# Quantised self-attention and cross-attention decoder layer with gated feed-forward

A Trainium2 kernel in raw Bass, and a series of changes to it. Each change is traced through the code, then its result is given.

The kernel processes 128 sequences in 32 groups of four, and each iteration works on several groups at different stages. `JOBS` lists the matrix products and transposes of the 16 steps of an iteration; they alternate between the two PSUM tensors `L[0]` and `L[1]`, and attention runs beside them as duos through `scores`, `turn` and `pv`. The tensor engine posts `job_done` for each job, and the scalar and vector engines post `emptied[bank]` when they have read the result. GPSIMD normalises the probabilities, computes the layer-norm factors and adds biases, while `sp` loads `xin` and `xr` and stores `xb3`. In the iterations all ordering between engines comes from counted semaphores whose thresholds are computed from the iteration number.

## The inputs

The reference program's inputs, by name, type and shape:

~~~text
x: float32 [128, 128, 256]
ctx_1024: float32 [128, 128, 256]
L0_xattn_ln1_g: float32 [256]
L0_xattn_ln1_b: float32 [256]
L0_xattn_ln2_g: float32 [256]
L0_xattn_ln2_b: float32 [256]
L0_xattn_ln3_g: float32 [256]
L0_xattn_ln3_b: float32 [256]
L0_xattn_a1_wq: float32 [256, 256]
L0_xattn_a1_wk: float32 [256, 256]
L0_xattn_a1_wv: float32 [256, 256]
L0_xattn_a1_wo: float32 [256, 256]
L0_xattn_a1_bo: float32 [256]
L0_xattn_a2_wq: float32 [256, 256]
L0_xattn_a2_wk: float32 [256, 256]
L0_xattn_a2_wv: float32 [256, 256]
L0_xattn_a2_wo: float32 [256, 256]
L0_xattn_a2_bo: float32 [256]
L0_xattn_ff_w1: float32 [256, 2048]
L0_xattn_ff_b1: float32 [2048]
L0_xattn_ff_w2: float32 [1024, 256]
L0_xattn_ff_b2: float32 [256]
L0_xattn_d_q1: float32 [1]
L0_xattn_d_k1: float32 [1]
L0_xattn_d_v1: float32 [1]
L0_xattn_d_w1: float32 [1]
L0_xattn_d_q2: float32 [1]
L0_xattn_d_k2: float32 [1]
L0_xattn_d_v2: float32 [1]
L0_xattn_d_w2: float32 [1]
~~~

## The kernel

This version passes the check below.

~~~python
from contextlib import ExitStack
import concourse.bass as bass
from concourse import mybir
F32, F32R, BF16, F16 = mybir.dt.float32, mybir.dt.float32r, mybir.dt.bfloat16, mybir.dt.float16
I8, U8, U16, I32 = mybir.dt.int8, mybir.dt.uint8, mybir.dt.uint16, mybir.dt.int32
ALU = mybir.AluOpType
ACT = mybir.ActivationFunctionType
AX = mybir.AxisListType
P = 128
NB, D, H = 128, 256, 16
DH = D // H
C = D // P
GS = 4
TOK = GS * P
NG = NB // GS
FF = 4 * D
FB = FF // P
EPS = 1e-5
SCALE = DH ** -0.5
FP16_1024 = 0x6400
STEPS = 16
LOOP = 10
ACT_SUMS = (0, 1)
JOBS = [
    [("wo2", 2), ("ctxT", 0), ("ctxT", 1), ("k2", 0)],
    [("k2", 1)],
    [("wo2", 3), ("v2", 0)],
    [("v2", 1)],
    [("ln2T", 0), ("ln2T", 1), ("wo1", 0), ("q2", 0)],
    [("q2", 1), ("ln3T", 0), ("ln3T", 1)],
    [("wo1", 1), ("gate", 0), ("gate", 1)],
    [("up", 0), ("up", 1), ("ln1T", 0), ("ln1T", 1)],
    [("wo1", 2), ("q1", 0), ("q1", 1)],
    [("gate", 2), ("gate", 3), ("k1", 0)],
    [("up", 2), ("up", 3), ("wo1", 3)],
    [("gate", 4), ("gate", 5), ("k1", 1)],
    [("up", 4), ("up", 5), ("wo2", 0)],
    [("gate", 6), ("gate", 7), ("v1", 0)],
    [("up", 6), ("up", 7), ("wo2", 1), ("v1", 1)],
    [("down", 0), ("down", 1)],
]
def group_of(kind, arg):
    if kind in ("ln1T", "q1", "k1", "v1"):
        return 1
    if kind == "wo1":
        return 0
    if kind in ("ctxT", "k2", "v2", "ln2T", "q2"):
        return -1
    if kind == "wo2":
        return -1 if arg < 2 else -2
    return -2
class Iteration:
    def __init__(self, i, like):
        self.i, self.like = i, like
        self.jobs = {}
        for step in JOBS:
            for kind, arg in step:
                if 0 <= like + group_of(kind, arg) < NG:
                    self.jobs[kind, arg] = len(self.jobs)
    def has(self, offset):
        return 0 <= self.like + offset < NG
    def step_jobs(self, t):
        return [j for j in JOBS[t] if j in self.jobs]
    def jobs_before(self):
        first = min(self.like, 2)
        before = sum(len(Iteration(k, k).jobs) for k in range(-1, first))
        if self.like <= 2:
            return before
        full = len(Iteration(2, 2).jobs)
        if self.like < NG - 1:
            return (self.i - 2) * full + before
        return (NG - 3) * full + before + sum(len(Iteration(k, k).jobs) for k in range(NG - 1, self.like))
    def job(self, kind, arg):
        return self.jobs_before() + self.jobs[kind, arg]
    def bank(self, kind, arg):
        return self.jobs[kind, arg] % 2
    def has_duo(self, t):
        return self.has(0) if t < STEPS // 2 else self.has(-1)
    def duo(self, t):
        if self.like == 0:
            return t
        if self.like == NG:
            return STEPS * (NG - 1) + t
        return self.i * STEPS + (t - STEPS // 2)
    def earlier(self):
        return Iteration(self.i - 1, self.like - 1)
    def back(self, t):
        return (self, t) if t >= 0 else (self.earlier(), t + STEPS)
def build(nc, a, out):
    ctx = ExitStack()
    with ctx:
        def sb(name, shape, dt):
            return ctx.enter_context(nc.sbuf_tensor(name, shape, dt))
        def sem(name):
            return ctx.enter_context(nc.semaphore(name))
        def split(name, shape):
            return sb(name + "_hi", shape, F32R), sb(name + "_lo", shape, F32R)
        W = {k: split(k, [P, C, D]) for k in ("q1", "k1", "v1", "wo1", "q2", "k2", "v2", "wo2")}
        W["w1"] = split("w1", [P, C, 2 * FF])
        W["w2"] = split("w2", [P, FB, D])
        ln_g = sb("ln_g", [P, 3, C], F32)
        ln_b = sb("ln_b", [P, 3, C], F32)
        delta = sb("delta", [P, 8], F32)
        inv_delta = sb("inv_delta", [P, 8], F32)
        row_scale = sb("row_scale", [P, 6, C], F32)
        out_scale = sb("out_scale", [P, 2], F32)
        score_scale = sb("score_scale", [P, 2], F32)
        bias_row = sb("bias_row", [P, 3, D], F32)
        v1_bias = sb("v1_bias", [P, D], F32)
        qk_bias = sb("qk_bias", [P, 3, C], F32)
        ff_bias = sb("ff_bias", [P, 2 * FB], F32)
        half_parity = sb("half_parity", [P, 2], F32)
        ident_f = sb("ident_f", [P, P], F32)
        ident_b = sb("ident_b", [P, P], BF16)
        minus_1024 = sb("minus_1024", [P, P], BF16)
        minus_half = sb("minus_half", [P, GS], F32)
        xin = sb("xin", [P, GS, D], F32)
        xr = sb("xr", [P, GS, D], F32)
        xa = sb("xa", [P, GS, D], F32)
        xb2 = sb("xb2", [P, GS, D], F32)
        x2 = sb("x2", [P, GS, D], F32)
        xb3 = sb("xb3", [P, GS, D], F32)
        bn = sb("bn", [P, 3, GS, 6], F32)
        mv = sb("mv", [P, 3, GS, 2], F32)
        var_eps = sb("var_eps", [P, 3, GS], F32)
        rstd = sb("rstd", [P, 3, GS], F32)
        hq_hi, hq_lo = split("hq", [P, C, TOK])
        hf_hi, hf_lo = split("hf", [P, C, TOK])
        q8 = sb("q8", [P, 2, 2, TOK], I8)
        v8 = sb("v8", [P, 2, D], I8)
        qb = [sb(f"qb{s}", [P, C, TOK], BF16) for s in (1, 2)]
        km = [sb(f"km{s}", [P, C, 2, TOK], BF16) for s in (1, 2)]
        vp = [sb(f"vp{s}", [P, GS, 2, H // 2, 32], BF16) for s in (1, 2)]
        o_hi = sb("o_hi", [P, 2, C, P], F32R)
        o_lo = sb("o_lo", [P, 2, C, P], F32R)
        gelu = sb("gelu", [P, 2, TOK], F32)
        ytmp = sb("ytmp", [P, 2, TOK], F32)
        y_hi, y_lo = split("y", [P, FB, TOK])
        ex = sb("ex", [P, 2, 1024], F32)
        negmax = sb("negmax", [P, 2, 8], F32)
        shift = sb("shift", [P, 2, 8], F32)
        total = sb("total", [P, 2, 8], F32)
        inv_total = sb("inv_total", [P, 2, 8], F32)
        pn = sb("pn", [P, 2, 1024], U8)
        pt = sb("pt", [P, 2, 1024], U16)
        S = ctx.enter_context(nc.psum_tensor("S", [P, 4, 512], F32))
        pT = ctx.enter_context(nc.psum_tensor("pT", [P, 1024], BF16))
        O = ctx.enter_context(nc.psum_tensor("O", [P, 512], F32))
        L = [ctx.enter_context(nc.psum_tensor(f"L{b}", [P, 512], F32)) for b in range(2)]
        par_in = sem("par_in"); w_in = sem("w_in"); const_done = sem("const_done"); const_pool = sem("const_pool")
        par_done = sem("par_done"); w_raw_used = sem("w_raw_used"); w_step = sem("w_step")
        x_in = sem("x_in"); ctx_in = sem("ctx_in"); xr_in = sem("xr_in"); out_done = sem("out_done")
        job_done = sem("job_done")
        emptied = [sem(f"emptied{b}") for b in range(2)]
        scores_done = sem("scores_done"); turned = sem("turned"); pv_done = sem("pv_done")
        max_done = sem("max_done"); shift_done = sem("shift_done"); exp_done = sem("exp_done")
        total_done = sem("total_done"); inv_done = sem("inv_done"); norm_done = sem("norm_done")
        pt_done = sem("pt_done"); o_hi_done = sem("o_hi_done"); o_lo_done = sem("o_lo_done")
        hi_done = {k: sem(f"{k}_hi") for k in ("ctxT", "ln1T", "ln2T", "ln3T")}
        bn_done = [sem(f"bn_done{s}") for s in (1, 2, 3)]
        mv_done = [sem(f"mv_done{s}") for s in (1, 2, 3)]
        eps_done = [sem(f"eps_done{s}") for s in (1, 2, 3)]
        rstd_done = [sem(f"rstd_done{s}") for s in (1, 2, 3)]
        norm_x = [sem(f"norm_x{s}") for s in (1, 2, 3)]
        qk_cast = [sem(f"qk_cast{s}") for s in (1, 2)]
        v_cast = [sem(f"v_cast{s}") for s in (1, 2)]
        xb1_done = sem("xb1_done"); xb2_done = sem("xb2_done")
        xb3_done = sem("xb3_done")
        y_hi_done = sem("y_hi_done"); y_lo_done = sem("y_lo_done")
        pool_waited = sem("pool_waited"); dve_waited = sem("dve_waited"); sp_waited = sem("sp_waited")
        x_v = a["x"].rearrange("(g b) s d -> g s b d", b=GS)
        ctx_v = a["ctx_1024"].rearrange("(g b) s d -> g s b d", b=GS)
        out_v = out.rearrange("(g b) s d -> g s b d", b=GS)
        def of_group(view, g):
            if isinstance(g, int):
                return view[g]
            return view[bass.ds(g, 1)].rearrange("o s b d -> (o s) b d")
        def wait(eng, s, value):
            if not isinstance(value, int) or value > 0:
                eng.wait_ge(s, value)
        def run(eng, body):
            for i in (-1, 0, 1):
                body(Iteration(i, i))
            with eng.Fori(2, NG - 1) as i:
                body(Iteration(i, LOOP))
            for i in (NG - 1, NG, NG + 1):
                body(Iteration(i, i))
        def half_before(it):
            if it.like == LOOP:
                return (it.i - 2) * (len(it.jobs) // 2) + Iteration(2, 2).jobs_before() // 2
            return it.jobs_before() // 2
        def wait_emptied(eng, it, kind, arg):
            eng.wait_ge(emptied[it.bank(kind, arg)], half_before(it) + it.jobs[kind, arg] // 2 + 1)
        def wait_bank(eng, it, kind, arg):
            wait(eng, emptied[it.bank(kind, arg)], half_before(it) + it.jobs[kind, arg] // 2)
        def wait_all_before(eng, it):
            for b in range(2):
                wait(eng, emptied[b], half_before(it))
        def wait_x2(eng, it):
            wait_emptied(eng, it, "wo2", 2)
            wait_emptied(eng, it, "wo2", 3)
        def unit(it, t):
            if it.like == 0:
                return t // 2
            if it.like == NG:
                return (STEPS * (NG - 1) + t) // 2
            return it.i * (STEPS // 2) + (t - STEPS // 2) // 2
        def wo_unit(it, kind, s):
            if kind == "wo1":
                return it, 2 * s
            return (it, 8 + 2 * s) if s < 2 else (it.earlier(), 8 + 2 * s)
        def cast_order(kind, arg):
            return {"q1": 0, "k1": 2, "k2": 0, "q2": 2}[kind] + arg
        block = ctx.enter_context(nc.Block())
        stage = ex[:, :, :].rearrange("p r n -> p (r n)")
        w_dram = {
            "q1": "a1_wq", "k1": "a1_wk", "v1": "a1_wv", "wo1": "a1_wo",
            "q2": "a2_wq", "k2": "a2_wk", "v2": "a2_wv", "wo2": "a2_wo",
        }
        PIECES = [["q1", "k1", "v1", "wo1"], ["q2", "k2", "v2", "wo2"], ["w1", 0], ["w1", 1], ["w2"]]
        @block.sync
        def _(sp):
            sp.sem_inc(out_done, 16)
            with nc.allow_non_contiguous_dma(reason="small parameters, once"):
                for s in range(3):
                    sp.dma_start(ln_g[:, s, :], a[f"ln{s + 1}_g"].rearrange("(c p) -> p c", p=P)).then_inc(par_in, 16)
                    sp.dma_start(ln_b[:, s, :], a[f"ln{s + 1}_b"].rearrange("(c p) -> p c", p=P)).then_inc(par_in, 16)
                for n, k in enumerate(("q1", "k1", "v1", "w1", "q2", "k2", "v2", "w2")):
                    sp.dma_start(delta[:, n:n + 1], a[f"d_{k}"].rearrange("(o n) -> o n", o=1).to_broadcast([P, 1])).then_inc(par_in, 16)
                for n, k in enumerate(("a1_bo", "a2_bo", "ff_b2")):
                    sp.dma_start(bias_row[:, n, :], a[k].rearrange("(o n) -> o n", o=1).to_broadcast([P, D])).then_inc(par_in, 16)
                sp.dma_start(ff_bias[:, :], a["ff_b1"].rearrange("(m p) -> p m", p=P)).then_inc(par_in, 16)
            for n, piece in enumerate(PIECES):
                wait(sp, w_step, n)
                if piece[0] == "w1":
                    sp.dma_start(stage, a["ff_w1"][piece[1] * P:(piece[1] + 1) * P, :]).then_inc(w_in, 64)
                elif piece[0] == "w2":
                    sp.dma_start(stage.rearrange("p (f n) -> p f n", f=FB),
                                 a["ff_w2"].rearrange("(f p) n -> p f n", p=P)).then_inc(w_in, 64)
                else:
                    for j, k in enumerate(piece):
                        sp.dma_start(stage[:, j * C * D:(j + 1) * C * D].rearrange("p (c n) -> p c n", c=C),
                                     a[w_dram[k]].rearrange("(c p) n -> p c n", p=P)).then_inc(w_in, 16)
            def body(it):
                i = it.i
                if it.has(1):
                    wait(sp, job_done, it.job("ctxT", 1) + 1 if it.has(-1) else it.jobs_before())
                    sp.sem_inc(sp_waited, 1)
                    sp.dma_start(xin[:, :, :], of_group(x_v, i + 1)).then_inc(x_in, 16)
                if it.has(0):
                    wait(sp, job_done, it.job("ln1T", 1) + 1 if it.has(1) else it.job("ctxT", 1) + 1)
                    sp.sem_inc(sp_waited, 1)
                    sp.dma_start(xin[:, :, :], of_group(ctx_v, i)).then_inc(ctx_in, 16)
                if it.has(1):
                    if it.has(0):
                        wait_emptied(sp, it, "wo1", 3)
                        sp.sem_inc(sp_waited, 1)
                        wait_emptied(sp, it, "wo1", 2)
                    sp.sem_inc(sp_waited, 1)
                    sp.dma_start(xr[:, :, :], of_group(x_v, i + 1)).then_inc(xr_in, 16)
                if it.has(-2):
                    for s in range(2):
                        wait_emptied(sp, it, "down", s)
                        sp.sem_inc(sp_waited, 1)
                        sp.dma_start(of_group(out_v, i - 2)[:, 2 * s:2 * s + 2, :],
                                     xb3[:, 2 * s:2 * s + 2, :]).then_inc(out_done, 16)
            run(sp, body)
            sp.wait_ge(out_done, NG * 2 * 16 + 16)
        @block.tensor
        def _(pe):
            bias_wide = gelu[:, 0, 0:C * P].rearrange("p (c n) -> p c n", c=C)
            pe.wait_ge(par_done, 1)
            for n, piece in enumerate(PIECES):
                pe.wait_ge(w_in, 64 * (n + 1))
                if piece[0] == "q1":
                    for j in range(2):
                        for m in range(C):
                            for c in range(C):
                                pe.matmul(L[0][:, j * C + m:j * C + m + 1],
                                          stage[:, (j * C + c) * D + m * P:(j * C + c) * D + (m + 1) * P],
                                          ln_b[:, 0, c:c + 1], start=c == 0, stop=c == C - 1)
                    for c in range(C):
                        last = pe.matmul(L[1][:, 0:D], bias_wide[:, c, :], stage[:, (2 * C + c) * D:(2 * C + c + 1) * D],
                                         start=c == 0, stop=c == C - 1)
                elif piece[0] == "q2":
                    for m in range(C):
                        for c in range(C):
                            last = pe.matmul(L[0][:, 2 * C + m:2 * C + m + 1], stage[:, c * D + m * P:c * D + (m + 1) * P],
                                             ln_b[:, 1, c:c + 1], start=c == 0, stop=c == C - 1)
                elif piece[0] == "w1":
                    c = piece[1]
                    for m in range(2 * FB):
                        last = pe.matmul(O[:, c * 2 * FB + m:c * 2 * FB + m + 1], stage[:, m * P:(m + 1) * P],
                                         ln_b[:, 2, c:c + 1], start=True, stop=True)
                else:
                    continue
                last.then_inc(w_raw_used, 1)
            pe.wait_ge(w_step, len(PIECES))
            def transposes(it, kind, c, src):
                for s in range(GS):
                    last = pe.transpose(L[it.bank(kind, c)][:, s * P:(s + 1) * P], src[:, s, c * P:(c + 1) * P], ident_f[:, :])
                last.then_inc(job_done, 1)
            def three_passes(dst, w, h, blocks, start_free=True):
                n = 0
                for c in range(blocks):
                    for x, y in ((0, 0), (0, 1), (1, 0)):
                        last = pe.matmul(dst, w(x, c), h(y, c), start=n == 0, stop=n == 3 * blocks - 1)
                        n += 1
                return last
            def feature_job(it, kind, arg, w, m, h):
                three_passes(L[it.bank(kind, arg)][:, :], lambda x, c: W[w][x][:, c, m * P:(m + 1) * P],
                             lambda y, c: h[y][:, c, :], C).then_inc(job_done, 1)
            def token_job(it, kind, arg, w, h, blocks):
                for s in range(2):
                    tok = slice((2 * arg + s) * P, (2 * arg + s + 1) * P)
                    last = three_passes(L[it.bank(kind, arg)][:, s * D:(s + 1) * D], lambda x, c: h[x][:, c, tok],
                                        lambda y, c: W[w][y][:, c, :], blocks)
                last.then_inc(job_done, 1)
            hq, hf, yy = (hq_hi, hq_lo), (hf_hi, hf_lo), (y_hi, y_lo)
            def wait_transposed(it, kind, arg, source):
                for c in range(C):
                    if it.bank(source, c) != it.bank(kind, arg):
                        wait_emptied(pe, it, source, c)
            def job(it, kind, arg):
                i = it.i
                wait_bank(pe, it, kind, arg)
                if kind == "ctxT":
                    pe.wait_ge(ctx_in, (i - 1) * 16 + 16)
                    transposes(it, kind, arg, xin)
                elif kind == "ln1T":
                    pe.wait_ge(norm_x[0], i + 2)
                    transposes(it, kind, arg, xin)
                elif kind == "ln2T":
                    pe.wait_ge(norm_x[1], i)
                    transposes(it, kind, arg, xa)
                elif kind == "ln3T":
                    pe.wait_ge(norm_x[2], i - 1)
                    transposes(it, kind, arg, x2)
                elif kind in ("q1", "k1", "q2", "k2"):
                    wait_transposed(it, kind, arg, {"q1": "ln1T", "k1": "ln1T", "q2": "ln2T", "k2": "ctxT"}[kind])
                    feature_job(it, kind, arg, kind, arg, hq)
                elif kind in ("v1", "v2"):
                    wait_transposed(it, kind, arg, {"v1": "ln1T", "v2": "ctxT"}[kind])
                    token_job(it, kind, arg, kind, hq, C)
                elif kind in ("gate", "up"):
                    wait_transposed(it, kind, arg, "ln3T")
                    feature_job(it, kind, arg, "w1", arg + (FB if kind == "gate" else 0), hf)
                elif kind == "down":
                    pe.wait_ge(y_hi_done, (i - 1) * FB)
                    pe.wait_ge(y_lo_done, (i - 1) * FB)
                    token_job(it, kind, arg, "w2", yy, FB)
                else:
                    src, step = wo_unit(it, kind, arg)
                    pe.wait_ge(o_lo_done, unit(src, step) + 1)
                    r = (step // 2) % 2
                    three_passes(L[it.bank(kind, arg)][:, 0:D], lambda x, c: (o_hi, o_lo)[x][:, r, c, :],
                                 lambda y, c: W[kind][y][:, c, :], C).then_inc(job_done, 1)
            def scores(it, t):
                n, att, s, hf_ = it.duo(t), t // 8, t // 2 % GS, t % 2
                wait(pe, exp_done, (n - 1) * 2)
                pe.wait_ge(qk_cast[att], (it.i - att + 1) * 4)
                for q in range(2):
                    p = 2 * hf_ + q
                    rows = slice(32 * p, 32 * p + 32)
                    for c in range(C):
                        last = pe.matmul(S[:, p, c * 256:(c + 1) * 256].rearrange("p (h k) -> p h k", h=2),
                                         qb[att][rows, c, s * P:(s + 1) * P], km[att][rows, c, :, s * P:(s + 1) * P],
                                         start=True, stop=True)
                last.then_inc(scores_done, 1)
            def turn(it, t):
                n, r = it.duo(t), t % 2
                pe.wait_ge(norm_done, n + 1)
                wait(pe, pt_done, n)
                pair = pn[:, r, :].bitcast(BF16)
                for m in range(4):
                    last = pe.transpose(pT[:, m * P:(m + 1) * P], pair[:, m * P:(m + 1) * P], ident_b[:, :])
                last.then_inc(turned, 1)
            def pv(it, t):
                n, att, s, hf_, r = it.duo(t), t // 8, t // 2 % GS, t % 2, t % 2
                if hf_ == 0:
                    wait(pe, o_lo_done, unit(it, t))
                    pe.wait_ge(v_cast[att], (it.i - att + 1) * 2)
                    for c in range(C):
                        for par in range(2):
                            pe.matmul(O[:, c * P:(c + 1) * P], vp[att][:, s, par, 4 * c:4 * c + 4, :].rearrange("p a n -> p (a n)"),
                                      minus_1024[:, :], start=(c, par) == (0, 0), stop=False, skip_group_check=True)
                pe.wait_ge(pt_done, n + 1)
                ptf = pt[:, r, :].bitcast(F16)
                for q in range(2):
                    p = 2 * hf_ + q
                    for c in range(C):
                        for par in range(2):
                            col = par * 512 + (2 * q + c) * P
                            last = pe.matmul(O[32 * p:32 * p + 32, c * P:(c + 1) * P],
                                             vp[att][:, s, par, 4 * c + p, :], ptf[:, col:col + P],
                                             start=False, stop=True, skip_group_check=True)
                last.then_inc(pv_done, 1)
            def body(it):
                for t in range(STEPS):
                    if it.has_duo(t):
                        scores(it, t)
                    b, bt = it.back(t - 2)
                    if b.has_duo(bt):
                        turn(b, bt)
                    for kind, arg in it.step_jobs(t):
                        job(it, kind, arg)
                    if b.has_duo(bt):
                        pv(b, bt)
            run(pe, body)
        @block.scalar
        def _(act):
            scale_reg = [act.alloc_register(f"score_scale{s}") for s in (1, 2)]
            act.wait_ge(par_done, 1)
            for s in range(2):
                act.reg_load(scale_reg[s], score_scale[0:1, s:s + 1].bitcast(I32))
            def exps(it, t, q):
                n, r, att = it.duo(t), t % 2, t // 8
                if q == 0:
                    act.wait_ge(shift_done, n + 1)
                    wait(act, norm_done, n - 1)
                for h in range(4 * q, 4 * q + 4):
                    kw = {"accum_out": total[:, r, h:h + 1]} if q >= 2 - ACT_SUMS[r] else {}
                    last = act.activation(ex[:, r, h * P:(h + 1) * P], S[:, 2 * r + q, (h % 4) * P:(h % 4 + 1) * P],
                                          ACT.Exp, bias=shift[:, r, h:h + 1], scale=scale_reg[att], **kw)
                last.then_inc(exp_done, 1)
            def o_out(it, t):
                act.wait_ge(pv_done, it.duo(t) + 1)
                act.activation(o_hi[:, t // 2 % 2, :, :].rearrange("p c n -> p (c n)"), O[:, 0:C * P],
                               ACT.Copy).then_inc(o_hi_done, 1)
            def job(it, kind, arg):
                i, bank = it.i, it.bank(kind, arg)
                if kind in ("ctxT", "ln1T", "ln2T", "ln3T"):
                    act.wait_ge(job_done, it.job(kind, arg) + 1)
                    dst = hf_hi if kind == "ln3T" else hq_hi
                    act.activation(dst[:, arg, :], L[bank][:, :], ACT.Copy).then_inc(hi_done[kind], 1)
                elif kind in ("q1", "k1", "q2", "k2"):
                    st = int(kind[1]) - 1
                    g = i + group_of(kind, arg)
                    k = cast_order(kind, arg)
                    act.wait_ge(job_done, it.job(kind, arg) + 1)
                    wait(act, qk_cast[st], g * 4 + k - 1)
                    col = {"q1": 0, "k1": 1, "q2": 2}.get(kind)
                    bias = 0.0 if col is None else qk_bias[:, col, arg:arg + 1]
                    act.activation(q8[:, st, k % 2, :], L[bank][:, :], ACT.Identity, bias=bias).then_inc(emptied[bank], 1)
                elif kind == "gate":
                    act.wait_ge(job_done, it.job(kind, arg) + 1)
                    if arg < 2:
                        wait_all_before(act, it)
                    else:
                        wait_emptied(act, it, "up", arg - 2)
                    act.activation(gelu[:, arg % 2, :], L[bank][:, :], ACT.Gelu,
                                   bias=ff_bias[:, FB + arg:FB + arg + 1]).then_inc(emptied[bank], 1)
            def body(it):
                for t in range(STEPS):
                    jobs = it.step_jobs(t)
                    for n in range(max(len(jobs), 2)):
                        if n < 2 and it.has_duo(t):
                            exps(it, t, n)
                        if n < len(jobs):
                            job(it, *jobs[n])
                    b, bt = it.back(t - 2)
                    if bt % 2 and b.has_duo(bt):
                        o_out(b, bt)
            run(act, body)
        @block.vector
        def _(dve):
            done = [0]
            def chain(ins):
                ins.then_inc(const_done, 1)
                done[0] += 1
                dve.wait_ge(const_done, done[0])
            chain(dve.memset(half_parity[:, 0:1], 0.0))
            chain(dve.memset(half_parity[:, 1:2], 1.0))
            for p in range(4):
                chain(dve.memset(half_parity[32 * p:32 * p + DH, 0:1], 1.0))
                chain(dve.memset(half_parity[32 * p:32 * p + DH, 1:2], 0.0))
            chain(dve.memset(minus_1024[:, :], -1024.0))
            chain(dve.memset(minus_half[:, :], -0.5))
            for s in range(2):
                chain(dve.memset(vp[s][:, :, :, :, :], 0.0))
            dve.wait_ge(par_in, 16 * 18)
            bias_wide = gelu[:, 0, 0:C * P].rearrange("p (c n) -> p c n", c=C)
            chain(dve.tensor_copy(bias_wide, ln_b[:, 0, :].unsqueeze(2).to_broadcast([P, C, P])))
            chain(dve.reciprocal(inv_delta[:, :], delta[:, :]))
            for n, (stg, d) in enumerate(((0, 0), (0, 1), (0, 2), (1, 4))):
                chain(dve.tensor_scalar(row_scale[:, n, :], ln_g[:, stg, :], inv_delta[:, d:d + 1], None, ALU.mult))
            for n, d in ((4, 5), (5, 6)):
                chain(dve.tensor_copy(row_scale[:, n, :], inv_delta[:, d:d + 1].to_broadcast([P, C])))
            for s in range(2):
                chain(dve.tensor_tensor(out_scale[:, s:s + 1], delta[:, 4 * s + 3:4 * s + 4], delta[:, 4 * s + 2:4 * s + 3], ALU.mult))
                chain(dve.tensor_scalar(score_scale[:, s:s + 1], delta[:, 4 * s:4 * s + 1], delta[:, 4 * s + 1:4 * s + 2], SCALE,
                                        ALU.mult, ALU.mult))
            dve.wait_ge(const_pool, 2)
            dve.tensor_copy(ident_b[:, :], ident_f[:, :]).then_inc(par_done, 1)
            def split_weight(name, src, sel, scale):
                hi, lo = W[name]
                for c, col in scale:
                    last = dve.tensor_scalar(src[:, c], src[:, c], col, None, ALU.mult)
                if scale:
                    chain(last)
                chain(dve.tensor_copy(sel(hi), src))
                return dve.tensor_tensor(sel(lo), src, sel(hi).bitcast(F32), ALU.subtract)
            used = 0
            for n, piece in enumerate(PIECES):
                dve.wait_ge(w_in, 64 * (n + 1))
                if piece[0] != "w2":
                    used += 1
                    dve.wait_ge(w_raw_used, used)
                if n == 0:
                    chain(dve.tensor_scalar(v1_bias[:, :], L[1][:, 0:D], inv_delta[:, 2:3], None, ALU.mult))
                    for j in range(2):
                        chain(dve.tensor_scalar(qk_bias[:, j, :], L[0][:, j * C:(j + 1) * C], inv_delta[:, j:j + 1], None, ALU.mult))
                if n == 1:
                    chain(dve.tensor_scalar(qk_bias[:, 2, :], L[0][:, 2 * C:3 * C], inv_delta[:, 4:5], None, ALU.mult))
                if n == 3:
                    for c in range(C):
                        chain(dve.tensor_tensor(ff_bias[:, :], O[:, c * 2 * FB:(c + 1) * 2 * FB], ff_bias[:, :], ALU.add))
                if piece[0] == "w1":
                    c = piece[1]
                    last = split_weight("w1", stage.rearrange("p (c n) -> p c n", c=1), lambda x: x[:, c:c + 1, :],
                                 [(0, ln_g[:, 2, c:c + 1])])
                elif piece[0] == "w2":
                    last = split_weight("w2", stage.rearrange("p (f n) -> p f n", f=FB), lambda x: x[:, :, :], [])
                else:
                    for j, k in enumerate(piece):
                        src = stage[:, j * C * D:(j + 1) * C * D].rearrange("p (c n) -> p c n", c=C)
                        if k[0] == "w":
                            cols = [(c, out_scale[:, n:n + 1]) for c in range(C)]
                        else:
                            rs = ("q1", "k1", "v1", "q2", "k2", "v2").index(k)
                            cols = [(c, row_scale[:, rs, c:c + 1]) for c in range(C)]
                        last = split_weight(k, src, lambda x: x[:, :, :], cols)
                last.then_inc(w_step, 1)
                dve.wait_ge(w_step, n + 1)
            def heads(ap):
                return ap.rearrange("p (h k) -> p h k", k=P)
            def row_max(it, t):
                n, r = it.duo(t), t % 2
                dve.wait_ge(scores_done, n + 1)
                wait(dve, exp_done, (n - 1) * 2)
                dve.tensor_reduce(negmax[:, r, :], heads(S[:, 2 * r:2 * r + 2, :].rearrange("p a n -> p (a n)")), AX.X, ALU.max,
                                  negate=True).then_inc(max_done, 1)
                dve.wait_ge(max_done, n + 1)
                dve.tensor_scalar(shift[:, r, :], negmax[:, r, :], score_scale[:, t // 8:t // 8 + 1], None,
                                  ALU.mult).then_inc(shift_done, 1)
            def row_sum(it, t):
                n, r = it.duo(t), t % 2
                dve.wait_ge(exp_done, (n + 1) * 2)
                m = 8 - 4 * ACT_SUMS[r]
                dve.tensor_reduce(total[:, r, 0:m], heads(ex[:, r, 0:m * P]), AX.X, ALU.add).then_inc(total_done, 1)
                dve.wait_ge(total_done, n + 1)
                wait(dve, norm_done, n - 1)
                dve.reciprocal(inv_total[:, r, :], total[:, r, :]).then_inc(inv_done, 1)
            def unpack(it, t):
                n, r = it.duo(t), t % 2
                dve.wait_ge(turned, n + 1)
                wait(dve, pv_done, n - 1)
                pairs = pT[:, 0:512].bitcast(U16)
                dve.tensor_scalar(pt[:, r, 0:512], pairs, 255, FP16_1024, ALU.bitwise_and, ALU.bitwise_or)
                dve.tensor_scalar(pt[:, r, 512:1024], pairs, 8, FP16_1024, ALU.logical_shift_right,
                                  ALU.bitwise_or).then_inc(pt_done, 1)
            def o_out(it, t):
                r = t // 2 % 2
                dve.wait_ge(o_hi_done, unit(it, t) + 1)
                flat = lambda x: x[:, r, :, :].rearrange("p c n -> p (c n)")
                dve.tensor_tensor(flat(o_lo), O[:, 0:C * P], flat(o_hi).bitcast(F32), ALU.subtract).then_inc(o_lo_done, 1)
            def job(it, kind, arg):
                i, bank = it.i, it.bank(kind, arg)
                g = i + group_of(kind, arg)
                if kind in ("ctxT", "ln1T", "ln2T", "ln3T"):
                    dve.wait_ge(job_done, it.job(kind, arg) + 1)
                    dve.wait_ge(hi_done[kind], g * C + arg + 1)
                    hi, lo = (hf_hi, hf_lo) if kind == "ln3T" else (hq_hi, hq_lo)
                    dve.tensor_tensor(lo[:, arg, :], L[bank][:, :], hi[:, arg, :].bitcast(F32),
                                      ALU.subtract).then_inc(emptied[bank], 1)
                elif kind in ("q1", "k1", "q2", "k2"):
                    st = int(kind[1]) - 1
                    k = cast_order(kind, arg)
                    wait_emptied(dve, it, kind, arg)
                    last_scores(it, st)
                    src = q8[:, st, k % 2, :]
                    if kind[0] == "q":
                        dve.tensor_copy(qb[st][:, arg, :], src).then_inc(qk_cast[st], 1)
                    else:
                        dve.tensor_scalar(km[st][:, arg, 0, :], src, half_parity[:, 0:1], None, ALU.mult)
                        dve.tensor_scalar(km[st][:, arg, 1, :], src, half_parity[:, 1:2], None,
                                          ALU.mult).then_inc(qk_cast[st], 1)
                elif kind in ("v1", "v2"):
                    st = int(kind[1]) - 1
                    dve.wait_ge(job_done, it.job(kind, arg) + 1)
                    wait(dve, v_cast[0], v_casts(it, st, arg, 0))
                    wait(dve, v_cast[1], v_casts(it, st, arg, 1))
                    src = L[bank][:, :].rearrange("p (s n) -> p s n", s=2)
                    if st == 0:
                        dve.tensor_tensor(v8[:, :, :], src, v1_bias[:, :].unsqueeze(1).to_broadcast([P, 2, D]),
                                          ALU.add).then_inc(emptied[bank], 1)
                    else:
                        dve.tensor_copy(v8[:, :, :], src).then_inc(emptied[bank], 1)
                    wait_emptied(dve, it, kind, arg)
                    last_products(it, st)
                    for par in range(2):
                        v_in = v8[:, :, :].rearrange("p s (a h d) -> p s a h d", h=2, d=DH)[:, :, :, par, :]
                        v_out = vp[st][:, 2 * arg:2 * arg + 2, par, :, par * DH:(par + 1) * DH]
                        last = dve.tensor_copy(v_out, v_in)
                    last.then_inc(v_cast[st], 1)
                elif kind == "wo1":
                    dve.wait_ge(job_done, it.job(kind, arg) + 1)
                    dve.wait_ge(xb1_done, g + 1)
                    dve.tensor_tensor(xa[:, arg, :], L[bank][:, 0:D], xr[:, arg, :], ALU.add).then_inc(emptied[bank], 1)
                elif kind == "wo2":
                    dve.wait_ge(job_done, it.job(kind, arg) + 1)
                    dve.wait_ge(xb2_done, g + 1)
                    dve.tensor_tensor(x2[:, arg, :], L[bank][:, 0:D], xb2[:, arg, :], ALU.add).then_inc(emptied[bank], 1)
                elif kind == "up":
                    dve.wait_ge(job_done, it.job(kind, arg) + 1)
                    wait_emptied(dve, it, "gate", arg)
                    if arg >= 2:
                        dve.wait_ge(y_lo_done, g * FB + arg - 1)
                    dve.scalar_tensor_tensor(out=ytmp[:, arg % 2, :], in0=L[bank][:, :], scalar=ff_bias[:, arg:arg + 1],
                                             in1=gelu[:, arg % 2, :], op0=ALU.add, op1=ALU.mult).then_inc(emptied[bank], 1)
                    wait_emptied(dve, it, kind, arg)
                    dve.tensor_copy(y_hi[:, arg, :], ytmp[:, arg % 2, :]).then_inc(y_hi_done, 1)
                elif kind == "down":
                    dve.wait_ge(job_done, it.job(kind, arg) + 1)
                    dve.wait_ge(xb3_done, g + 1)
                    dst = xb3[:, 2 * arg:2 * arg + 2, :].rearrange("p s n -> p (s n)")
                    dve.tensor_tensor(dst, L[bank][:, :], dst, ALU.add).then_inc(emptied[bank], 1)
            def v_casts(it, st, arg, other):
                if other == st:
                    return (it.i + (1 if st == 0 else -1)) * 2 + arg
                if st == 0:
                    return it.i * 2 if it.has(-1) else 0
                return (it.i + 1) * 2 if it.has(0) else NG * 2
            def last_scores(it, st):
                if st == 0 and it.has(0):
                    dve.wait_ge(scores_done, it.duo(7) + 1)
                if st == 1 and it.earlier().has(-1):
                    dve.wait_ge(scores_done, it.earlier().duo(15) + 1)
            def last_products(it, st):
                if st == 0 and it.has(0):
                    dve.wait_ge(pv_done, it.duo(7) + 1)
                if st == 1 and it.earlier().has(-1):
                    dve.wait_ge(pv_done, it.earlier().duo(15) + 1)
            def ln_stats(it, st, x, g):
                for s in range(GS):
                    last = dve.bn_stats(bn[:, st, s, :], x[:, s, :])
                last.then_inc(bn_done[st], 1)
                dve.wait_ge(bn_done[st], g + 1)
                dve.sem_inc(dve_waited, 1)
                for s in range(GS):
                    last = dve.bn_aggr(mv[:, st, s, :], bn[:, st, s, :])
                last.then_inc(mv_done[st], 1)
            def ln_norm(it, st, x, g):
                dve.wait_ge(rstd_done[st], g + 1)
                for s in range(GS):
                    last = dve.tensor_scalar(x[:, s, :], x[:, s, :], mv[:, st, s, 0:1], rstd[:, st, s:s + 1],
                                             ALU.subtract, ALU.mult)
                last.then_inc(norm_x[st], 1)
            def layer_norms(it, t):
                i = it.i
                if t == 1 and it.has(-1):
                    wait_all_before(dve, it)
                    ln_stats(it, 1, xa, i - 1)
                if t == 3 and it.has(-1):
                    dve.wait_ge(xb2_done, i)
                    ln_norm(it, 1, xa, i - 1)
                if t == 3 and it.has(-2):
                    wait_x2(dve, it)
                    ln_stats(it, 2, x2, i - 2)
                if t == 4 and it.has(-2):
                    dve.wait_ge(xb3_done, i - 1)
                    ln_norm(it, 2, x2, i - 2)
                if t == 5 and it.has(1):
                    dve.wait_ge(x_in, (i + 2) * 16)
                    ln_stats(it, 0, xin, i + 1)
                if t == 6 and it.has(1):
                    ln_norm(it, 0, xin, i + 1)
            def body(it):
                for t in range(STEPS):
                    b1, t1 = it.back(t - 1)
                    b2, t2 = it.back(t - 2)
                    work = []
                    if it.has_duo(t):
                        row_max(it, t)
                    jobs = it.step_jobs(t)
                    layer_norms(it, t)
                    if jobs:
                        job(it, *jobs[0])
                    if b1.has_duo(t1):
                        row_sum(b1, t1)
                    for j in jobs[1:2]:
                        job(it, *j)
                    if b2.has_duo(t2):
                        unpack(b2, t2)
                    for j in jobs[2:]:
                        job(it, *j)
                    if t2 % 2 and b2.has_duo(t2):
                        o_out(b2, t2)
            run(dve, body)
        @block.gpsimd
        def _(pool):
            pool.memset(ident_f[:, :], 0.0).then_inc(const_pool, 1)
            pool.wait_ge(const_pool, 1)
            pool.affine_select(out=ident_f[:, :], in_=ident_f[:, :], compare_op=ALU.not_equal, fill=1.0, base=0,
                               pattern=[[-1, P]], channel_multiplier=1).then_inc(const_pool, 1)
            pool.wait_ge(par_done, 1)
            def normalise(it, t):
                n, r, att = it.duo(t), t % 2, t // 8
                pool.wait_ge(inv_done, n + 1)
                wait(pool, turned, n - 1)
                pool.sem_inc(pool_waited, 1)
                view = pn[:, r, :].rearrange("p (m k h) -> p m h k", m=4, h=2)
                for h in range(8):
                    last = pool.tensor_scalar(view[:, h // 2, h % 2, :], ex[:, r, h * P:(h + 1) * P],
                                              inv_total[:, r, h:h + 1], inv_delta[:, 4 * att + 3:4 * att + 4],
                                              ALU.mult, ALU.mult)
                last.then_inc(norm_done, 1)
            def ln_rstd(it, st, g):
                pool.wait_ge(mv_done[st], g + 1)
                pool.sem_inc(pool_waited, 1)
                pool.tensor_scalar(var_eps[:, st, :], mv[:, st, :, 1], EPS, None, ALU.add).then_inc(eps_done[st], 1)
                pool.wait_ge(eps_done[st], g + 1)
                pool.tensor_tensor(rstd[:, st, :], var_eps[:, st, :], minus_half[:, :], ALU.pow).then_inc(rstd_done[st], 1)
            def with_bias(dst, src, n):
                return pool.tensor_tensor(dst[:, :, :], src[:, :, :], bias_row[:, n, :].unsqueeze(1).to_broadcast([P, GS, D]),
                                          ALU.add)
            def body(it):
                i = it.i
                for t in range(STEPS):
                    b1, t1 = it.back(t - 1)
                    if t == 0 and it.has(0):
                        pool.wait_ge(xr_in, (i + 1) * 16)
                        with_bias(xr, xr, 0).then_inc(xb1_done, 1)
                    if t == 1 and it.has(-1):
                        ln_rstd(it, 1, i - 1)
                    if t == 3 and it.has(-1):
                        if it.has(-2):
                            wait_x2(pool, it)
                        else:
                            wait_all_before(pool, it)
                        with_bias(xb2, xa, 1).then_inc(xb2_done, 1)
                    if t == 3 and it.has(-2):
                        ln_rstd(it, 2, i - 2)
                        wait_x2(pool, it)
                        pool.wait_ge(out_done, (i - 2) * 32 + 16)
                        with_bias(xb3, x2, 2).then_inc(xb3_done, 1)
                    if t == 5 and it.has(1):
                        ln_rstd(it, 0, i + 1)
                    if b1.has_duo(t1):
                        normalise(b1, t1)
                    for kind, arg in it.step_jobs(t):
                        if kind == "up":
                            g = i - 2
                            pool.wait_ge(y_hi_done, g * FB + arg + 1)
                            pool.tensor_tensor(y_lo[:, arg, :], ytmp[:, arg % 2, :], y_hi[:, arg, :].bitcast(F32),
                                               ALU.subtract).then_inc(y_lo_done, 1)
            run(pool, body)
_INS = ["x", "ctx_1024", "ln1_g", "ln1_b", "ln2_g", "ln2_b", "ln3_g", "ln3_b", "a1_wq", "a1_wk", "a1_wv", "a1_wo", "a1_bo",
        "a2_wq", "a2_wk", "a2_wv", "a2_wo", "a2_bo", "ff_w1", "ff_b1", "ff_w2", "ff_b2",
        "d_q1", "d_k1", "d_v1", "d_w1", "d_q2", "d_k2", "d_v2", "d_w2"]
def kernel(**inputs):
    import numpy as np
    import concourse.bacc as bacc
    from concourse.bass_utils import run_bass_kernel_spmd
    nc = bacc.Bacc("TRN2", target_bir_lowering=False, num_devices=1)
    arrays, aps = {}, {}
    for name in _INS:
        full = name if name in ("x", "ctx_1024") else "L0_xattn_" + name
        arr = np.ascontiguousarray(inputs[full])
        arrays["in_" + name] = arr
        aps[name] = nc.dram_tensor("in_" + name, arr.shape, mybir.dt.from_np(arr.dtype), kind="ExternalInput").ap()
    out = nc.dram_tensor("out", (NB, P, D), F32, kind="ExternalOutput").ap()
    build(nc, aps, out)
    return run_bass_kernel_spmd(nc, [arrays], core_ids=[0]).results[0]["out"]
~~~

## The check

Each version is built for the chip and then run in the instruction-level simulator with its race detector on. The run must end, and the outputs must be finite and agree with the reference within bounds. A version can fail by a data race (a PSUM bank conflict among them), a semaphore race, a deadlock, NaN or inf, wrong values, a read of memory that it has not written, or a refusal by the build. The simulator fills memory that was never written with NaN and refuses most reads of bytes that still belong to an earlier tile.

## Change 1, to the kernel above

~~~diff
--- before.py
+++ after.py
@@ -220,7 +220,6 @@
         PIECES = [["q1", "k1", "v1", "wo1"], ["q2", "k2", "v2", "wo2"], ["w1", 0], ["w1", 1], ["w2"]]
         @block.sync
         def _(sp):
-            sp.sem_inc(out_done, 16)
             with nc.allow_non_contiguous_dma(reason="small parameters, once"):
                 for s in range(3):
                     sp.dma_start(ln_g[:, s, :], a[f"ln{s + 1}_g"].rearrange("(c p) -> p c", p=P)).then_inc(par_in, 16)
@@ -249,23 +248,19 @@
                     sp.dma_start(xin[:, :, :], of_group(x_v, i + 1)).then_inc(x_in, 16)
                 if it.has(0):
                     wait(sp, job_done, it.job("ln1T", 1) + 1 if it.has(1) else it.job("ctxT", 1) + 1)
-                    sp.sem_inc(sp_waited, 1)
                     sp.dma_start(xin[:, :, :], of_group(ctx_v, i)).then_inc(ctx_in, 16)
                 if it.has(1):
                     if it.has(0):
                         wait_emptied(sp, it, "wo1", 3)
-                        sp.sem_inc(sp_waited, 1)
                         wait_emptied(sp, it, "wo1", 2)
-                    sp.sem_inc(sp_waited, 1)
                     sp.dma_start(xr[:, :, :], of_group(x_v, i + 1)).then_inc(xr_in, 16)
                 if it.has(-2):
                     for s in range(2):
                         wait_emptied(sp, it, "down", s)
-                        sp.sem_inc(sp_waited, 1)
                         sp.dma_start(of_group(out_v, i - 2)[:, 2 * s:2 * s + 2, :],
                                      xb3[:, 2 * s:2 * s + 2, :]).then_inc(out_done, 16)
             run(sp, body)
-            sp.wait_ge(out_done, NG * 2 * 16 + 16)
+            sp.wait_ge(out_done, NG * 2 * 16)
         @block.tensor
         def _(pe):
             bias_wide = gelu[:, 0, 0:C * P].rearrange("p (c n) -> p c n", c=C)
@@ -717,6 +712,7 @@
                 last.then_inc(norm_done, 1)
             def ln_rstd(it, st, g):
                 pool.wait_ge(mv_done[st], g + 1)
+                wait(pool, norm_x[st], g)
                 pool.sem_inc(pool_waited, 1)
                 pool.tensor_scalar(var_eps[:, st, :], mv[:, st, :, 1], EPS, None, ALU.add).then_inc(eps_done[st], 1)
                 pool.wait_ge(eps_done[st], g + 1)
@@ -742,7 +738,7 @@
                     if t == 3 and it.has(-2):
                         ln_rstd(it, 2, i - 2)
                         wait_x2(pool, it)
-                        pool.wait_ge(out_done, (i - 2) * 32 + 16)
+                        wait(pool, out_done, (i - 2) * 32)
                         with_bias(xb3, x2, 2).then_inc(xb3_done, 1)
                     if t == 5 and it.has(1):
                         ln_rstd(it, 0, i + 1)
~~~

The change drops the opening 16 on `out_done` and the offsets matching it, removes four `sp_waited` increments, and adds a `norm_x[st]` wait to `ln_rstd`. Two things are to be checked: whether the new `out_done` thresholds cover every store that reads `xb3` before it is rewritten, and whether each `dma_start` on `sp` still starts only after all the waits before it.

Iterations 2 to 33 each issue two stores that post 16 apiece, so `out_done` gains 32 per group and 32 × 32 = 1024 in all. `wait(pool, out_done, (i - 2) * 32)` asks for both stores of every group before `i - 2`. The stores of group `i - 2` cannot fill that count early: they follow the `down` adds, which need the `xb3_done` posted by the `with_bias` behind this wait. The closing `NG * 2 * 16` is 1024, the whole total.

No engine waits on `sp_waited`, so its increments ordered nothing. The Trainium skill's page "DMA: Bandwidth & Descriptors" states that a semaphore wait is taken on the issuing sequencer before dispatch. Each `dma_start` therefore still follows the waits printed above it: `job_done` for `xin`, `wo1` 3 and 2 for `xr`, and `down` for `xb3`.

The added `norm_x[st]` wait asks for `ln_norm` of groups 0 to g - 1. `dve` runs those before the `ln_stats` whose `mv_done` is awaited one line earlier, so it can always be met.

Verdict: it passes the check.

Result: the version passed the check.

## Change 2, on top of change 1

~~~diff
--- before.py
+++ after.py
@@ -248,15 +248,19 @@
                     sp.dma_start(xin[:, :, :], of_group(x_v, i + 1)).then_inc(x_in, 16)
                 if it.has(0):
                     wait(sp, job_done, it.job("ln1T", 1) + 1 if it.has(1) else it.job("ctxT", 1) + 1)
+                    sp.sem_inc(sp_waited, 1)
                     sp.dma_start(xin[:, :, :], of_group(ctx_v, i)).then_inc(ctx_in, 16)
                 if it.has(1):
                     if it.has(0):
                         wait_emptied(sp, it, "wo1", 3)
+                        sp.sem_inc(sp_waited, 1)
                         wait_emptied(sp, it, "wo1", 2)
+                    sp.sem_inc(sp_waited, 1)
                     sp.dma_start(xr[:, :, :], of_group(x_v, i + 1)).then_inc(xr_in, 16)
                 if it.has(-2):
                     for s in range(2):
                         wait_emptied(sp, it, "down", s)
+                        sp.sem_inc(sp_waited, 1)
                         sp.dma_start(of_group(out_v, i - 2)[:, 2 * s:2 * s + 2, :],
                                      xb3[:, 2 * s:2 * s + 2, :]).then_inc(out_done, 16)
             run(sp, body)
@@ -312,10 +316,6 @@
                                         lambda y, c: W[w][y][:, c, :], blocks)
                 last.then_inc(job_done, 1)
             hq, hf, yy = (hq_hi, hq_lo), (hf_hi, hf_lo), (y_hi, y_lo)
-            def wait_transposed(it, kind, arg, source):
-                for c in range(C):
-                    if it.bank(source, c) != it.bank(kind, arg):
-                        wait_emptied(pe, it, source, c)
             def job(it, kind, arg):
                 i = it.i
                 wait_bank(pe, it, kind, arg)
@@ -332,13 +332,16 @@
                     pe.wait_ge(norm_x[2], i - 1)
                     transposes(it, kind, arg, x2)
                 elif kind in ("q1", "k1", "q2", "k2"):
-                    wait_transposed(it, kind, arg, {"q1": "ln1T", "k1": "ln1T", "q2": "ln2T", "k2": "ctxT"}[kind])
+                    wait_emptied(pe, it, {"q1": "ln1T", "k1": "ln1T", "q2": "ln2T", "k2": "ctxT"}[kind], 0)
+                    wait_emptied(pe, it, {"q1": "ln1T", "k1": "ln1T", "q2": "ln2T", "k2": "ctxT"}[kind], 1)
                     feature_job(it, kind, arg, kind, arg, hq)
                 elif kind in ("v1", "v2"):
-                    wait_transposed(it, kind, arg, {"v1": "ln1T", "v2": "ctxT"}[kind])
+                    wait_emptied(pe, it, {"v1": "ln1T", "v2": "ctxT"}[kind], 0)
+                    wait_emptied(pe, it, {"v1": "ln1T", "v2": "ctxT"}[kind], 1)
                     token_job(it, kind, arg, kind, hq, C)
                 elif kind in ("gate", "up"):
-                    wait_transposed(it, kind, arg, "ln3T")
+                    wait_emptied(pe, it, "ln3T", 0)
+                    wait_emptied(pe, it, "ln3T", 1)
                     feature_job(it, kind, arg, "w1", arg + (FB if kind == "gate" else 0), hf)
                 elif kind == "down":
                     pe.wait_ge(y_hi_done, (i - 1) * FB)
~~~

The change restores the `sp_waited` increments and replaces `wait_transposed` with unconditional `wait_emptied` calls on both transposed blocks of the source. Two things are to be checked: whether each `emptied` count now awaited can be reached before the waiting `pe` job itself runs, and whether both blocks of `hq` or `hf`, high and low parts, are written before the matmuls read them.

`wait_emptied` asks for `half_before(it)` plus index // 2 + 1, and `wait_bank` for `half_before(it)` plus index // 2. A source block in the same bank as the job has an index at least two smaller, so the newly added wait never exceeds the `wait_bank` just passed. In a full iteration `("q1", 0)` is job 23 and asks bank 1 for 11 past `half_before(it)`; `("ln1T", 1)` is job 21 and also asks for 10 + 1 = 11. The wait on the other bank was there before, so no count is asked for that the job did not already need.

For each block `act` writes the high part and posts `hi_done`. `dve` waits for `g * C + arg + 1`, and its subtraction writes the low part and posts `emptied`. Two such posts cover all four pieces of `hq` or `hf`.

The next overwrite starts only after `job_done` of a later transpose on `pe`. By the Trainium skill's page "TensorE: Matmul & The Clock Gate" matmuls complete in program order, so the readers have finished by then.

Verdict: it passes the check.

Result: the version passed the check.

## Change 3, on top of change 1

~~~diff
--- before.py
+++ after.py
@@ -248,15 +248,19 @@
                     sp.dma_start(xin[:, :, :], of_group(x_v, i + 1)).then_inc(x_in, 16)
                 if it.has(0):
                     wait(sp, job_done, it.job("ln1T", 1) + 1 if it.has(1) else it.job("ctxT", 1) + 1)
+                    sp.sem_inc(sp_waited, 1)
                     sp.dma_start(xin[:, :, :], of_group(ctx_v, i)).then_inc(ctx_in, 16)
                 if it.has(1):
                     if it.has(0):
                         wait_emptied(sp, it, "wo1", 3)
+                        sp.sem_inc(sp_waited, 1)
                         wait_emptied(sp, it, "wo1", 2)
+                    sp.sem_inc(sp_waited, 1)
                     sp.dma_start(xr[:, :, :], of_group(x_v, i + 1)).then_inc(xr_in, 16)
                 if it.has(-2):
                     for s in range(2):
                         wait_emptied(sp, it, "down", s)
+                        sp.sem_inc(sp_waited, 1)
                         sp.dma_start(of_group(out_v, i - 2)[:, 2 * s:2 * s + 2, :],
                                      xb3[:, 2 * s:2 * s + 2, :]).then_inc(out_done, 16)
             run(sp, body)
@@ -625,7 +629,7 @@
                     return (it.i + (1 if st == 0 else -1)) * 2 + arg
                 if st == 0:
                     return it.i * 2 if it.has(-1) else 0
-                return (it.i + 1) * 2 if it.has(0) else NG * 2
+                return (it.i + 1) * 2
             def last_scores(it, st):
                 if st == 0 and it.has(0):
                     dve.wait_ge(scores_done, it.duo(7) + 1)
~~~

The change restores four `sp_waited` increments and makes `v_casts` return `(it.i + 1) * 2` for the second attention without a case for the end. Two things are to be checked: whether each `dma_start` on `sp` follows the waits that protect its buffers, and whether `v_cast[0]` gets as many increments as every `v2` job waits for, including iteration `NG`.

`sp` is one instruction stream, and every restored `sp.sem_inc(sp_waited, 1)` stands between a wait and a later line of that stream. No engine waits on `sp_waited`. The loads of `xin` still follow `job_done`, the load of `xr` still follows `wo1` 3 and 2, and each store still follows its `down`, so this place holds.

`v1` posts `v_cast[0]` twice per group, in iterations -1 to 30, which makes 64 for `NG` = 32. `it.has(0)` is false in iteration 32, where the version it starts from returned `NG * 2` = 64. The expression now gives 33 × 2 = 66, and `v2` still has group 31 to do there.

`dve` stops on that wait for `("v2", 0)`, job 6 of the iteration, and so never posts `emptied[0]` for it. `pe` finishes job 7 and parks in `wait_bank` for `("ln2T", 0)`, job 8, also bank 0. `act` awaits that transpose's `job_done`, `pool` awaits `mv_done[2]` from a later point of `dve`, and `sp` awaits `down`. Only `v1` could raise the count, and none remains, so the circle is closed.

Verdict: it deadlocks.

Result: the version deadlocked.

~~~text
DeadlockException: Deadlock detected!
simulate(): machine quiescent with 7 timeline(s) still parked — deadlock:
  The program has branches, so an instruction said to be still to come may never run.
  Core 0: DVE is stuck at I-6754 (EventSemaphore, just before kernel.py:597): v_cast1 (Sem147) is 64 and must be >= 66. Everything found on this core that adds to it has run; DVE I-6270 (TensorCopy, kernel.py:603) is the last in program order.
  Core 0: ACT is stuck at I-4730 (Activation, kernel.py:434): job_done (Sem111) is 1424 and must be >= 1425. PE I-3060 (Matmult, kernel.py:300) would add 1, but comes 4 instructions after I-3056, where PE is stuck; 47 more instructions would add to it.
[cut]
~~~

## Change 4, on top of change 1

~~~diff
--- before.py
+++ after.py
@@ -248,15 +248,19 @@
                     sp.dma_start(xin[:, :, :], of_group(x_v, i + 1)).then_inc(x_in, 16)
                 if it.has(0):
                     wait(sp, job_done, it.job("ln1T", 1) + 1 if it.has(1) else it.job("ctxT", 1) + 1)
+                    sp.sem_inc(sp_waited, 1)
                     sp.dma_start(xin[:, :, :], of_group(ctx_v, i)).then_inc(ctx_in, 16)
                 if it.has(1):
                     if it.has(0):
                         wait_emptied(sp, it, "wo1", 3)
+                        sp.sem_inc(sp_waited, 1)
                         wait_emptied(sp, it, "wo1", 2)
+                    sp.sem_inc(sp_waited, 1)
                     sp.dma_start(xr[:, :, :], of_group(x_v, i + 1)).then_inc(xr_in, 16)
                 if it.has(-2):
                     for s in range(2):
                         wait_emptied(sp, it, "down", s)
+                        sp.sem_inc(sp_waited, 1)
                         sp.dma_start(of_group(out_v, i - 2)[:, 2 * s:2 * s + 2, :],
                                      xb3[:, 2 * s:2 * s + 2, :]).then_inc(out_done, 16)
             run(sp, body)
@@ -703,8 +707,8 @@
                 n, r, att = it.duo(t), t % 2, t // 8
                 pool.wait_ge(inv_done, n + 1)
                 wait(pool, turned, n - 1)
-                pool.sem_inc(pool_waited, 1)
                 view = pn[:, r, :].rearrange("p (m k h) -> p m h k", m=4, h=2)
+                pool.wait_ge(par_done, 1)
                 for h in range(8):
                     last = pool.tensor_scalar(view[:, h // 2, h % 2, :], ex[:, r, h * P:(h + 1) * P],
                                               inv_total[:, r, h:h + 1], inv_delta[:, 4 * att + 3:4 * att + 4],
@@ -713,7 +717,7 @@
             def ln_rstd(it, st, g):
                 pool.wait_ge(mv_done[st], g + 1)
                 wait(pool, norm_x[st], g)
-                pool.sem_inc(pool_waited, 1)
+                pool.wait_ge(par_done, 1)
                 pool.tensor_scalar(var_eps[:, st, :], mv[:, st, :, 1], EPS, None, ALU.add).then_inc(eps_done[st], 1)
                 pool.wait_ge(eps_done[st], g + 1)
                 pool.tensor_tensor(rstd[:, st, :], var_eps[:, st, :], minus_half[:, :], ALU.pow).then_inc(rstd_done[st], 1)
@@ -730,10 +734,9 @@
                     if t == 1 and it.has(-1):
                         ln_rstd(it, 1, i - 1)
                     if t == 3 and it.has(-1):
+                        wait_all_before(pool, it)
                         if it.has(-2):
                             wait_x2(pool, it)
-                        else:
-                            wait_all_before(pool, it)
                         with_bias(xb2, xa, 1).then_inc(xb2_done, 1)
                     if t == 3 and it.has(-2):
                         ln_rstd(it, 2, i - 2)
~~~

The change restores the `sp_waited` increments, puts `par_done` waits where `pool_waited` was incremented, and calls `wait_all_before` on `pool` whenever `xb2` is written. Two things are to be checked: whether `normalise` and `ln_rstd` remain ordered after all their waits without the `pool_waited` increments, and whether the `emptied` counts in `wait_all_before` are reachable before `xb2_done` is posted.

`pool_waited` is incremented and never awaited, and `par_done` reached 1 before `pool` entered its loop, so both kinds of line pass at once. In `normalise` the wait for `inv_done` at n + 1 covers `inv_total`, and through the `exp_done` wait in `row_sum` also `ex` of duo n. The wait for `turned` at n - 1 means that duo n - 2 has left the same `pn` slot. Both stand ahead of the eight `tensor_scalar` calls. In `ln_rstd` the waits on `mv_done[st]` and `norm_x[st]` likewise stand ahead of `var_eps`.

`wait_all_before` asks each bank for `half_before(it)`. Where `it.has(-2)` holds, `wait_x2` asks for more: `("wo2", 2)` is job 0, one past that count in bank 0, and `("wo2", 3)` is job 5, three past it in bank 1. The new call adds nothing there, and in iteration 1 it was made already.

The jobs of earlier iterations need `xb2_done`, `xb3_done` and `y_lo_done` only for groups that `pool` served one iteration or more before. All counts are reachable, and `xb2_done` follows.

Verdict: it passes the check.

Result: the version passed the check.

## Change 5, to the kernel above

~~~diff
--- before.py
+++ after.py
@@ -30,14 +30,14 @@
     [("q2", 1), ("ln3T", 0), ("ln3T", 1)],
     [("wo1", 1), ("gate", 0), ("gate", 1)],
     [("up", 0), ("up", 1), ("ln1T", 0), ("ln1T", 1)],
-    [("wo1", 2), ("q1", 0), ("q1", 1)],
-    [("gate", 2), ("gate", 3), ("k1", 0)],
-    [("up", 2), ("up", 3), ("wo1", 3)],
-    [("gate", 4), ("gate", 5), ("k1", 1)],
-    [("up", 4), ("up", 5), ("wo2", 0)],
-    [("gate", 6), ("gate", 7), ("v1", 0)],
-    [("up", 6), ("up", 7), ("wo2", 1), ("v1", 1)],
-    [("down", 0), ("down", 1)],
+    [("wo1", 2), ("gate", 2), ("gate", 3)],
+    [("up", 2), ("up", 3), ("q1", 0)],
+    [("wo1", 3), ("gate", 4), ("gate", 5)],
+    [("up", 4), ("up", 5), ("q1", 1), ("k1", 0)],
+    [("wo2", 0), ("gate", 6), ("gate", 7)],
+    [("up", 6), ("up", 7), ("k1", 1)],
+    [("wo2", 1), ("v1", 0), ("v1", 1), ("down", 0)],
+    [("down", 1), ("down", 2), ("down", 3)],
 ]
 def group_of(kind, arg):
     if kind in ("ln1T", "q1", "k1", "v1"):
@@ -84,6 +84,8 @@
         return self.i * STEPS + (t - STEPS // 2)
     def earlier(self):
         return Iteration(self.i - 1, self.like - 1)
+    def ahead(self, t):
+        return (self, t) if t < STEPS else (Iteration(self.i + 1, self.like + 1), t - STEPS)
     def back(self, t):
         return (self, t) if t >= 0 else (self.earlier(), t + STEPS)
 def build(nc, a, out):
@@ -260,7 +262,9 @@
                     sp.dma_start(xr[:, :, :], of_group(x_v, i + 1)).then_inc(xr_in, 16)
                 if it.has(-2):
                     for s in range(2):
-                        wait_emptied(sp, it, "down", s)
+                        wait_emptied(sp, it, "down", 2 * s)
+                        sp.sem_inc(sp_waited, 1)
+                        wait_emptied(sp, it, "down", 2 * s + 1)
                         sp.sem_inc(sp_waited, 1)
                         sp.dma_start(of_group(out_v, i - 2)[:, 2 * s:2 * s + 2, :],
                                      xb3[:, 2 * s:2 * s + 2, :]).then_inc(out_done, 16)
@@ -348,7 +352,9 @@
                 elif kind == "down":
                     pe.wait_ge(y_hi_done, (i - 1) * FB)
                     pe.wait_ge(y_lo_done, (i - 1) * FB)
-                    token_job(it, kind, arg, "w2", yy, FB)
+                    tok = slice(arg * P, (arg + 1) * P)
+                    three_passes(L[it.bank(kind, arg)][:, 0:D], lambda x, c: yy[x][:, c, tok],
+                                 lambda y, c: W["w2"][y][:, c, :], FB).then_inc(job_done, 1)
                 else:
                     src, step = wo_unit(it, kind, arg)
                     pe.wait_ge(o_lo_done, unit(src, step) + 1)
@@ -453,11 +459,14 @@
             def body(it):
                 for t in range(STEPS):
                     jobs = it.step_jobs(t)
-                    for n in range(max(len(jobs), 2)):
-                        if n < 2 and it.has_duo(t):
-                            exps(it, t, n)
-                        if n < len(jobs):
-                            job(it, *jobs[n])
+                    early = 1 if jobs and jobs[0][0] != "gate" else 0
+                    for j in jobs[:early]:
+                        job(it, *j)
+                    if it.has_duo(t):
+                        exps(it, t, 0)
+                        exps(it, t, 1)
+                    for j in jobs[early:]:
+                        job(it, *j)
                     b, bt = it.back(t - 2)
                     if bt % 2 and b.has_duo(bt):
                         o_out(b, bt)
@@ -623,8 +632,7 @@
                 elif kind == "down":
                     dve.wait_ge(job_done, it.job(kind, arg) + 1)
                     dve.wait_ge(xb3_done, g + 1)
-                    dst = xb3[:, 2 * arg:2 * arg + 2, :].rearrange("p s n -> p (s n)")
-                    dve.tensor_tensor(dst, L[bank][:, :], dst, ALU.add).then_inc(emptied[bank], 1)
+                    dve.tensor_tensor(xb3[:, arg, :], L[bank][:, 0:D], xb3[:, arg, :], ALU.add).then_inc(emptied[bank], 1)
             def v_casts(it, st, arg, other):
                 if other == st:
                     return (it.i + (1 if st == 0 else -1)) * 2 + arg
@@ -679,20 +687,17 @@
                 for t in range(STEPS):
                     b1, t1 = it.back(t - 1)
                     b2, t2 = it.back(t - 2)
-                    work = []
                     if it.has_duo(t):
                         row_max(it, t)
+                    if b1.has_duo(t1):
+                        row_sum(b1, t1)
                     jobs = it.step_jobs(t)
-                    layer_norms(it, t)
                     if jobs:
                         job(it, *jobs[0])
-                    if b1.has_duo(t1):
-                        row_sum(b1, t1)
-                    for j in jobs[1:2]:
-                        job(it, *j)
                     if b2.has_duo(t2):
                         unpack(b2, t2)
-                    for j in jobs[2:]:
+                    layer_norms(it, t)
+                    for j in jobs[1:]:
                         job(it, *j)
                     if t2 % 2 and b2.has_duo(t2):
                         o_out(b2, t2)
~~~

The change rearranges the later steps of `JOBS`, splits `down` into four jobs, and reorders the `act` and `dve` step bodies. Two things are to be checked: whether every wait in the new engine orders is met by work not queued behind it, and whether `bank`, `half_before` and the `emptied` waits guarding the `xb3` stores stay exact with four `down` jobs.

On `act` the first job of step t, unless it is a `gate`, now precedes `exps` of t. `pe` issues that job after `scores` of t and `turn` of t - 2, which need `exps` and `normalise` of duo t - 2, both from earlier steps. On `dve`, `row_sum` of t - 1 needs `act`'s previous step, and `unpack` of t - 2 needs a `turn` that `pe` issues ahead of the step's jobs. `layer_norms` now runs after these, but its results at t = 3, 4 and 6 feed `ln2T`, `ln3T` and `ln1T` in steps 4, 5 and 7. The new `JOBS` keeps the orders that other waits count on: from 2 on, `gate` n follows `up` n - 2, and `q1` 0, `q1` 1, `k1` 0 and `k1` 1 keep their order. No wait depends on work queued behind it.

A full iteration has 48 jobs; the partial ones have 8, 12, 24, 40, 36 and 24. All are even, so `half_before` is exact for each bank. In a full iteration `down` 0 to 3 are jobs 44 to 47: their waits ask both banks for 23 past that count, then both for 24. Store s waits for `down` 2s and 2s + 1, the two adds that write its rows of `xb3`. `out_done` still holds 16 plus 32 per group, matching `(i - 2) * 32 + 16`.

Verdict: it passes the check.

Result: the version passed the check.
